# A change to a kernel

A Trainium2 kernel in Tile for eight cores. Each change is traced through the code before it is run; then its result is given, and at the end why.

## The kernel

This version passes the check below. Lines that stand in the diff are not repeated here, as marked.

~~~python
import numpy as np
import concourse.bass as bass
from concourse import mybir
from concourse.masks import make_identity
BF = mybir.dt.bfloat16
F32 = mybir.dt.float32
FR = mybir.dt.float32r
AF = mybir.ActivationFunctionType
OP = mybir.AluOpType
AX = mybir.AxisListType
ALL = [list(range(8))]
NP = 77
LNEXP, GELU = "natural_log_exp_and_others", "gelu_and_others"
def input_shard_spec():
    e = ("core_a", "core_b", "hbm")
    return {
        "x": ("core_a", ("core_b", "hbm"), None),
        "cond_1024": ("core_a", None),
        "ctx_1024": ("core_a", None, None),
        "L0_ffn_w_gate": (e, None, None),
        "L0_ffn_w_up": (e, None, None),
        "L0_ffn_w_down": (e, None, None),
    }
def kernel(tc, ins, outs):
    nc = tc.nc
    V, A, G, T, S = nc.vector, nc.scalar, nc.gpsimd, nc.tensor, nc.sync
    out = outs[0]
    X = lambda n: ins["L0_xcond_" + n].ap()
    W = lambda n: ins["L0_ffn_" + n].ap()
    with tc.sbuf_pool(name="per", bufs=1) as P, tc.sbuf_pool(name="wk", bufs=2) as K, \
            tc.psum_pool(name="ps", bufs=2) as Q:
        every = [P.tile([128, 8, 768], BF, name=f"every{e}") for e in range(4)]
        stx = [P.tile([128, 8, 4], F32, name=f"stx{t}") for t in range(3)]
# ... lines 34 to 80 stand in the diff
    for c in range(2):
# ... lines 82 to 87 stand in the diff
    mat(S, "shg", W("sh_gate"))
# ... lines 89 to 106 stand in the diff
    V.memset(mhalf[:], -0.5)
    epst = P.tile([128, 1], F32, name="epst")
    V.memset(epst[:], 1e-5)
# ... lines 110 to 115 stand in the diff
    def rsq(src, np_, name, scale=1.0):
        n = src.shape[1]
        l = K.tile([128, n], F32, name=name + "l")
        r = K.tile([128, n], F32, name=name + "r")
# ... lines 120 to 268 stand in the diff
            T.transpose(tp[:, b * 128:(b + 1) * 128], wnat[:, e, b * 128:(b + 1) * 128], idb[:])
        return tp
    def expert_out(e, tp):
        mine = P.tile([128, 768], BF, name=f"mine{e}")
        A.copy(out=mine[:], in_=tp[:])
        cc.remote_dma_broadcast_einops(every[e][:], mine[:], remote_sem=cc.sems[e], repeat="R p f -> S p R f")
        cc.wait_inc(cc.sems[e], 16, acquire=[every[e][:]])
    def shared_in(i):
        tp = bank("O", [128, 2, 256], BF)
        for c in range(2):
            for o in range(2):
                T.transpose(tp[:, c, o * 128:(o + 1) * 128], raw[["shg", "shu", "shd"][i]][:, o, c * 128:(c + 1) * 128],
                            idb[:])
        return tp
    def shared_out(i, tp):
        A.copy(out=sh[:, i], in_=tp[:])
    def gate_in():
        gps = bank("O", [128, 2, 32], BF)
        for c in range(2):
            T.transpose(gps[:, c], gwn[:, c * 128:(c + 1) * 128], idb[:32, :32])
        return gps
    def warm(n):
# ... lines 291 to 324 stand in the diff
            nm = K.tile([NP, 2], F32, name="nm")
            for m in range(2):
                V.tensor_tensor_reduce(out=ls[:, m], in0=lg[m][:], in1=Rb[:NP], scale=1.0, scalar=-3.0e38,
                                       op0=OP.mult, op1=OP.max, accum_out=nm[:, m:m + 1])
                V.tensor_scalar(out=st[:NP, m:m + 1], in0=nm[:, m:m + 1], scalar1=-1.0, scalar2=None, op0=OP.mult)
                A.activation(out=e[:, m], in_=ls[:, m], func=AF.Exp, bias=st[:NP, m:m + 1], scale=1.0,
                             accum_out=st[:NP, 2 + m:3 + m])
            cc.remote_dma_broadcast_einops(stx[t][:], st[:], remote_sem=cc.sems[4 + t], repeat="R p f -> S p R f")
            cc.wait_inc(cc.sems[4 + t], 16, acquire=[stx[t][:]])
# ... lines 334 to 342 stand in the diff
                nms.append((n_, mvs[j]))
            if t == 2:
                shared_out(0, ti[0])
            else:
                expert_out(2 * t, ti[0])
            grp = stx[t][:NP, bass.ds(off, 4), :]
            d = K.tile([NP, 2, 4], F32, name="d")
            for c in range(2):
                V.tensor_scalar(out=d[:, c], in0=grp[:, :, c], scalar1=st[:NP, c:c + 1], scalar2=-80.0,
                                op0=OP.subtract, op1=OP.max)
            w = K.tile([NP, 2, 4], F32, name="w")
            A.activation(out=w[:], in_=d[:], func=AF.Exp, scale=-1.0)
            if t == 2:
                shared_out(1, ti[1])
                t2 = shared_in(2)
                shared_out(2, t2)
                t3 = gate_in()
                A.copy(out=gwT[:], in_=t3[:])
            else:
                expert_out(2 * t + 1, ti[1])
            ws = K.tile([NP, 2, 4], F32, name="ws")
            Ss = K.tile([NP, 2], F32, name="Ss")
            for c in range(2):
                V.scalar_tensor_tensor(out=ws[:, c], in0=w[:, c], scalar=1.0, in1=grp[:, :, 2 + c],
                                       op0=OP.mult, op1=OP.mult, accum_out=Ss[:, c:c + 1])
            V.reciprocal(out=Ss[:], in_=Ss[:])
            fVU = K.tile([NP, 2, 258], FR, name="fVU")
            for m in range(2):
                V.tensor_scalar(out=fVU[:, m], in0=VU[:, m], scalar1=Ss[:, m:m + 1], scalar2=None, op0=OP.mult)
            A.preload_act_table_set(GELU)
            for j in J:
                for m in range(2):
                    T.matmul(up[j][:], lhsT=e[:, m, j * 128:(j + 1) * 128], rhs=fVU[:, m], start=False, stop=(m == 1))
            sn, np_, gT = [], [], []
            for j in J:
                rd = K.tile([128, 1], F32, name=f"rd{j}")
                V.reciprocal(out=rd[:], in_=up[j][:, 256:257])
                q = K.tile([128, 256], F32, name=f"sn{j}")
                V.scalar_tensor_tensor(out=q[:], in0=up[j][:, 0:256], scalar=rd[:], in1=s[j][:], op0=OP.mult,
                                       op1=OP.add)
                sn.append(q)
                np_.append(flip(bank, T, q, idf))
            rms = []
            warm(2)
            for j in J:
                jk = K.tile([128, 256], F32, name=f"jk{j}")
                m2 = K.tile([128, 1], F32, name=f"m2{j}")
                A.activation(out=jk[:], in_=sn[j][:], func=AF.Square, bias=nms[j][0][:], scale=1.0, accum_out=m2[:])
                v2 = K.tile([128, 1], F32, name=f"v2{j}")
                G.tensor_scalar(out=v2[:], in0=m2[:], scalar1=1.0 / 256, scalar2=1e-5, op0=OP.mult, op1=OP.add)
                rm = K.tile([128, 1], F32, name=f"rm{j}")
                G.tensor_tensor(out=rm[:], in0=v2[:], in1=mhalf[:], op=OP.pow)
                rms.append(rm)
            op = []
            nT = K.tile([128, 2, 256], FR, name="nT")
            for j in J:
                V.tensor_copy(out=nT[:, :, j * 128:(j + 1) * 128], in_=np_[j][:])
            hp = [bank("B", [128, 256]) for o in range(2)]
            rp = bank("O", [128, 2, 128])
            Rm = K.tile([128, 256], F32, name="Rm")
            for o in range(2):
                for c in range(2):
                    T.matmul(hp[o][:], lhsT=w1g[:, c, o * 128:(o + 1) * 128], rhs=nT[:, c],
                             start=(c == 0), stop=(c == 1))
                if o == 0:
                    for j in J:
                        T.transpose(rp[:, j], rms[j][:, 0:1].to_broadcast([128, 128]), idf[:])
            warm(2)
            A.copy(out=Rm[:], in_=rp[:].rearrange("p j k -> p (j k)"))
            for o in range(2):
                hh = K.tile([128, 256], F32, name="hh")
                V.tensor_tensor(out=hh[:], in0=hp[o][:], in1=Rm[:], op=OP.mult)
                gT.append(K.tile([128, 256], FR, name=f"gT{o}"))
# ... lines 416 to 422 stand in the diff
                for j in J:
                    T.matmul(op[j][:], lhsT=gT[c][:, j * 128:(j + 1) * 128], rhs=w2c[:, c], start=False, stop=(c == 1))
            warm(7)
            for j in J:
                s3.append(K.tile([128, 256], F32, name=f"s3{j}"))
                V.scalar_tensor_tensor(out=s3[j][:], in0=sn[j][:], scalar=nms[j][1][:, 0:1], in1=op[j][:],
                                       op0=OP.subtract, op1=OP.add)
                a.append(K.tile([128, 256], F32, name=f"a{j}"))
                G.tensor_tensor(out=a[j][:], in0=s3[j][:], in1=gp_b[:], op=OP.mult)
            mv3.append(mstat(s3[0][:], "lp0"))
            m3 = K.tile([128, 1], F32, name="m3")
            jk = K.tile([128, 256], F32, name="jk1")
            A.activation(out=jk[:], in_=s3[1][:], func=AF.Square, accum_out=m3[:])
            r3.append(rsq(mv3[0][:, 1:2], 128, "lp0"))
            r3.append(rsq(m3[:], 128, "lp1", scale=1.0 / 256))
            for j in J:
# ... lines 439 to 453 stand in the diff
        for c in range(2):
            T.transpose(tp[:, c], h[:, c * 128:(c + 1) * 128], idf[:])
        hi = P.tile([128, 2, 128], BF, name=f"hi{j}")
        lo = P.tile([128, 2, 128], BF, name=f"lo{j}")
        A.copy(out=hi[:], in_=tp[:])
        V.tensor_tensor(out=lo[:], in0=tp[:], in1=hi[:], op=OP.subtract)
        hTs.append((hi, lo))
    A.preload_act_table(AF.Silu)
    for j in J:
        rl = bank("B", [128, 32])
        for i, a in enumerate(hTs[j]):
            for c in range(2):
                T.matmul(rl[:], lhsT=a[:, c], rhs=gwT[:, c], start=(i + c == 0), stop=(i + c == 2))
        combs.append(route(K, P, V, A, rl, gb_b, tie, j))
    for j in J:
        hT, cb = hTs[j][0], combs[j]
        o = bank("O", [128, 256])
        gps = bank("A", [128, 2, 128])
        ups = bank("B", [128, 2, 128])
        for w_, ps in ((0, gps), (1, ups)):
            for q in range(2):
                for c in range(2):
                    T.matmul(ps[:, q], lhsT=sh[:, w_, c, q * 128:(q + 1) * 128], rhs=hT[:, c],
                             start=(c == 0), stop=(c == 1))
        sg = K.tile([128, 2, 128], BF, name="ssg")
        A.activation(out=sg[:], in_=gps[:], func=AF.Silu)
        ac = K.tile([128, 2, 128], BF, name="sac")
        V.tensor_tensor(out=ac[:], in0=ups[:], in1=sg[:], op=OP.mult)
        for q in range(2):
            T.matmul(o[:], lhsT=ac[:, q], rhs=sh[:, 2, q], start=(q == 0), stop=False)
        for b in range(8):
            ex = [(el, r) for el in range(4) for r in range(8)][b * 4:b * 4 + 4]
            cps = bank("C", [128, 4, 128])
            gps = bank("A", [128, 4, 128])
            ups = bank("B", [128, 4, 128])
            for k, (el, r) in enumerate(ex):
                ee = r * 4 + el
                T.matmul(cps[:, k], lhsT=cb[:, ee:ee + 1].to_broadcast([128, 128]), rhs=idb[:],
                         start=True, stop=True)
            for ps, base in ((ups, 256), (gps, 0)):
                for k, (el, r) in enumerate(ex):
                    for c in range(2):
                        T.matmul(ps[:, k], lhsT=every[el][:, r, base + c * 128:base + (c + 1) * 128],
                                 rhs=hT[:, c], start=(c == 0), stop=(c == 1))
            sg = K.tile([128, 4, 128], BF, name="sg")
            cs = K.tile([128, 4, 128], BF, name="cs")
            uc = K.tile([128, 4, 128], BF, name="uc")
            ac = K.tile([128, 4, 128], BF, name="ac")
            A.copy(out=cs[:], in_=cps[:])
            V.tensor_tensor(out=uc[:], in0=ups[:], in1=cs[:], op=OP.mult)
            A.activation(out=sg[:], in_=gps[:], func=AF.Silu)
            V.tensor_tensor(out=ac[:], in0=uc[:], in1=sg[:], op=OP.mult)
            for k, (el, r) in enumerate(ex):
                T.matmul(o[:], lhsT=ac[:, k], rhs=every[el][:, r, 512:768], start=False, stop=(b == 7 and k == 3))
        y = P.tile([128, 256], BF, name=f"y{j}")
        V.tensor_tensor(out=y[:], in0=o[:], in1=x2[j][:], op=OP.add)
        cc.remote_dma_broadcast_einops(yall[j][:], y[:], remote_sem=cc.sems[7 + j], repeat="R p f -> S p R f")
        cc.wait_inc(cc.sems[7 + j], 16, acquire=[yall[j][:]])
        S.dma_start(
            out=out[:, :, :].flatten_outer_dims().rearrange("(r p j) d -> p r j d", p=128, j=2)[:, :, j, :],
            in_=yall[j][:])
def flip(bank, T, z, idf):
    tp = bank("A", [128, 2, 128])
    for c in range(2):
        T.transpose(tp[:, c], z[:, c * 128:(c + 1) * 128], idf[:])
    return tp
def spread(bank, T, r, idf):
    rp = bank("O", [128, 128])
    T.transpose(rp[:], r[:, 0:1].to_broadcast([128, 128]), idf[:])
    return rp
def route(K, P, V, A, rl, gb_b, tie, j):
    th = K.tile([128, 32], F32, name="th")
    A.activation(out=th[:], in_=rl[:], func=AF.Tanh, scale=0.5)
    sc = K.tile([128, 32], F32, name="sc")
    V.tensor_scalar(out=sc[:], in0=th[:], scalar1=0.5, scalar2=0.5, op0=OP.mult, op1=OP.add)
    sb = K.tile([128, 8, 2, 2], F32, name="sb")
    V.tensor_tensor(out=sb[:].rearrange("p a b c -> p (a b c)"), in0=sc[:], in1=gb_b[:], op=OP.add)
    m = K.tile([128, 8, 2], F32, name="gm")
    sm = K.tile([128, 8, 2], F32, name="gsm")
    V.tensor_tensor(out=m[:], in0=sb[:, :, :, 0], in1=sb[:, :, :, 1], op=OP.max)
    V.tensor_tensor(out=sm[:], in0=sb[:, :, :, 0], in1=sb[:, :, :, 1], op=OP.add)
    g1 = K.tile([128, 8], F32, name="g1")
    g2 = K.tile([128, 8], F32, name="g2")
    V.tensor_tensor(out=g1[:], in0=m[:, :, 0], in1=m[:, :, 1], op=OP.add)
    V.tensor_tensor(out=g2[:], in0=sm[:, :, 0], in1=sm[:, :, 1], op=OP.max)
    V.tensor_tensor(out=g1[:], in0=g1[:], in1=g2[:], op=OP.max)
    t8 = K.tile([128, 8], F32, name="t8")
    V.max(out=t8[:], in_=g1[:])
    mk = K.tile([128, 8, 4], F32, name="mk")
    V.scalar_tensor_tensor(out=mk[:], in0=g1[:].unsqueeze(2).to_broadcast([128, 8, 4]), scalar=t8[:, 3:4],
                           in1=sb[:].rearrange("p a b c -> p a (b c)"), op0=OP.is_ge, op1=OP.mult)
    mf = mk[:].rearrange("p a b -> p (a b)")
    V.tensor_tensor(out=mf, in0=mf, in1=tie[:], op=OP.add)
    e8 = K.tile([128, 8], F32, name="e8")
    V.max(out=e8[:], in_=mf)
    w = K.tile([128, 32], F32, name="rw")
    sw = K.tile([128, 1], F32, name="sw")
    V.scalar_tensor_tensor(out=w[:], in0=mf, scalar=e8[:, 7:8], in1=sc[:], op0=OP.is_ge, op1=OP.mult,
                           accum_out=sw[:])
    V.tensor_scalar(out=sw[:], in0=sw[:], scalar1=1e-20, scalar2=None, op0=OP.add)
    V.reciprocal(out=sw[:], in_=sw[:])
    cb = P.tile([128, 32], BF, name=f"cb{j}")
    V.tensor_scalar(out=cb[:], in0=w[:], scalar1=sw[:], scalar2=2.5, op0=OP.mult, op1=OP.mult)
    return cb
~~~

## The check

Each version is built for the chip and then run in the instruction-level simulator with its race detector on. The run must end, and the outputs must be finite and agree with the reference within bounds. A version can fail by a data race, a semaphore race, a deadlock, NaN or inf, wrong values, a read of memory that it has not written, or a refusal by the build. The simulator fills memory that was never written with NaN and refuses most reads of bytes that still belong to an earlier tile. Tile gives a tile its slot at its first write; tiles of one tag take their slots in the order in which the code first writes them, while other ready work may be reordered; a deadlock over slots is found when the kernel is built.

## Change 1, to the kernel above

~~~diff
--- before.py
+++ after.py
@@ -34,47 +34,54 @@
         yall = [P.tile([128, 8, 256], BF, name=f"yall{j}") for j in range(2)]
         with tc.collective(replica_groups=ALL, sems=9,
                            shared_outs=[t[:] for t in every + stx + yall]) as cc:
-            with tc.manual_schedule(engines={mybir.EngineType.Activation}):
-                body(tc, nc, V, A, G, T, S, ins, out, X, W, P, K, Q, every, stx, yall, cc)
+            ET = mybir.EngineType
+            with tc.manual_schedule(engines={ET.Activation}):
+                with tc.manual_schedule(engines={ET.PE, ET.DVE}):
+                    r = body(tc, nc, V, A, G, T, S, ins, out, X, W, P, K, Q, every, stx, yall, cc)
+                ffn(tc, nc, V, A, G, T, S, out, P, K, every, yall, cc, *r)
 def body(tc, nc, V, A, G, T, S, ins, out, X, W, P, K, Q, every, stx, yall, cc):
     pid = V.partition_id()
     off = nc.s_assert_le((pid >> 2) << 2, 4)
     def bank(tag, shape, dt=F32):
         return Q.tile(shape, dt, tag=tag, name=tag)
+    raw = {}
+    def vec(eng, t, i, n):
+        eng.dma_start(out=t[i:i + 1, :], in_=X(n).unsqueeze(0))
+    def mat(eng, name, src):
+        t = P.tile([128, 2, 256], BF, name="raw_" + name)
+        eng.dma_start(out=t[:], in_=src.rearrange("(c p) j -> p c j", p=128))
+        raw[name] = t
+    def bcast(eng, name, src):
+        t = P.tile([128, src.shape[-1]], BF, name="bc_" + name)
+        eng.dma_start(out=t[:], in_=src.partition_broadcast(128))
+        return t
     ctx = P.tile([NP, 2, 256], BF, name="ctx")
     S.dma_start(out=ctx[:], in_=ins["ctx_1024"].ap()[0].rearrange("(p j) d -> p j d", j=2))
     x = P.tile([128, 2, 256], BF, name="x")
     A.dma_start(out=x[:], in_=ins["x"].ap()[0].rearrange("(p j) d -> p j d", j=2))
-    raw = {}
-    def mat(eng, name, src):
-        t = P.tile([128, 2, 256], BF, name="raw_" + name)
-        eng.dma_start(out=t[:], in_=src.rearrange("(c p) j -> p c j", p=128))
-        raw[name] = t
-    VA = ["lnkv_g", "lnkv_b", "bk", "lnq_g"]
-    VB = ["bv", "lnm_g", "lnm_b", "b1"]
-    vecs = [P.tile([4, 256], BF, name=f"vecs{i}") for i in range(2)]
-    for i, n in enumerate(VA):
-        G.dma_start(out=vecs[0][i:i + 1, :], in_=X(n).unsqueeze(0))
-    def bcast(eng, name, src):
-        t = P.tile([128, src.shape[-1]], BF, name="bc_" + name)
-        eng.dma_start(out=t[:], in_=src.partition_broadcast(128))
-        return t
+    VN = [["lnkv_g", "lnkv_b"], ["bk", "bv"], ["lnm_g", "lnm_b", "b1"]]
+    vecs = [P.tile([len(v), 256], BF, name=f"vecs{i}") for i, v in enumerate(VN)]
+    for i, n in enumerate(VN[0]):
+        vec(S, vecs[0], i, n)
+    ls_b = bcast(S, "ls", X("q_logsig")[0, 0])
     mat(S, "wk", X("wk"))
-    mat(A, "wq", X("wq"))
-    ls_b = bcast(S, "ls", X("q_logsig")[0, 0])
+    mat(S, "wq", X("wq"))
     mu_b = bcast(S, "mu", X("q_mu")[0, 0])
+    for i, n in enumerate(VN[1]):
+        vec(S, vecs[1], i, n)
+    lq_b = bcast(S, "lq", X("lnq_g"))
     mat(S, "wv", X("wv"))
     mat(S, "wu", X("wu"))
-    for i, n in enumerate(VB):
-        G.dma_start(out=vecs[1][i:i + 1, :], in_=X(n).unsqueeze(0))
+    idf = P.tile([128, 128], F32, name="idf")
+    make_identity(nc, idf[:])
+    for i, n in enumerate(VN[2]):
+        vec(G, vecs[2], i, n)
     rows = P.tile([1, 3, 256], BF, name="rows")
     G.dma_start(out=rows[:, 0], in_=X("bu").unsqueeze(0))
     G.dma_start(out=rows[:, 1], in_=X("b2").unsqueeze(0))
     G.dma_start(out=rows[:, 2], in_=ins["cond_1024"].ap())
     mat(S, "w1", X("w1"))
     mat(S, "w2", X("w2"))
-    gp_b = bcast(S, "gp", X("lnp_g"))
-    bp_b = bcast(S, "bp", X("lnp_b"))
     wnat = P.tile([128, 4, 768], BF, name="wnat")
     S.dma_start(out=wnat[:, :, 0:256], in_=W("w_gate").rearrange("e i h -> i e h"))
     S.dma_start(out=wnat[:, :, 256:512], in_=W("w_up").rearrange("e i h -> i e h"))
@@ -82,6 +89,8 @@
         S.dma_start(
             out=wnat[:, :, 512 + c * 128:640 + c * 128],
             in_=W("w_down")[:, c * 128:(c + 1) * 128, :].rearrange("e h i -> h e i"))
+    gp_b = bcast(S, "gp", X("lnp_g"))
+    bp_b = bcast(S, "bp", X("lnp_b"))
     gwn = P.tile([32, 256], BF, name="gwn")
     S.dma_start(out=gwn[:], in_=W("gate_w"))
     gb_b = bcast(S, "gb", W("gate_bias"))
@@ -89,18 +98,12 @@
     mat(S, "shu", W("sh_up"))
     mat(S, "shd", W("sh_down"))
     A.preload_act_table_set(LNEXP)
-    idb = P.tile([128, 128], BF, name="idb")
-    make_identity(nc, idb[:])
-    idf = P.tile([128, 128], F32, name="idf")
-    make_identity(nc, idf[:])
-    ones = P.tile([1, 128], BF, name="ones")
-    V.memset(ones[:], 1.0)
-    onesr = P.tile([1, 128], FR, name="onesr")
-    V.tensor_copy(out=onesr[:], in_=ones[:])
     one77 = P.tile([128, 128], F32, name="one77")
     V.memset(one77[:], 1.0)
-    one77r = P.tile([NP, 128], FR, name="one77r")
-    V.tensor_copy(out=one77r[:], in_=one77[:NP])
+    onesr = P.tile([1, 128], FR, name="onesr")
+    V.tensor_copy(out=onesr[:], in_=one77[:1])
+    eps77 = P.tile([NP, 128], FR, name="eps77")
+    V.tensor_scalar(out=eps77[:], in0=one77[:NP], scalar1=1e-8, scalar2=None, op0=OP.mult)
     mean_r = P.tile([128, 128], FR, name="mean_r")
     V.tensor_scalar(out=mean_r[:], in0=one77[:], scalar1=1.0 / 256, scalar2=None, op0=OP.mult)
     mhalf = P.tile([128, 1], F32, name="mhalf")
@@ -110,6 +113,11 @@
     stl = [P.tile([128, 4], F32, name=f"st{t}") for t in range(3)]
     for t in stl:
         V.memset(t[:], 0.0)
+    VU = P.tile([NP, 2, 258], FR, name="VU")
+    for m in range(2):
+        V.tensor_copy(out=VU[:, m, 256:258], in_=one77[:NP, 0:2])
+    idb = P.tile([128, 128], BF, name="idb")
+    V.tensor_copy(out=idb[:], in_=idf[:])
     tie = P.tile([128, 32], F32, name="tie")
     G.iota(tie[:], pattern=[[1, 32]], base=0, channel_multiplier=0, allow_small_or_imprecise_dtypes=True)
     G.tensor_scalar(out=tie[:], in0=tie[:], scalar1=-1e-30, scalar2=None, op0=OP.mult)
@@ -120,149 +128,170 @@
         A.activation(out=l[:np_], in_=src, func=AF.Ln, bias=epst[:np_], scale=scale)
         A.activation(out=r[:np_], in_=l[:np_], func=AF.Exp, scale=-0.5)
         return r
-    def stats(s, np_, name):
+    def bn(s, np_, name):
         st = K.tile([128, 6], F32, name=name + "st")
+        V.bn_stats(out=st[:np_], in_=s)
+        return st
+    def agg(st, np_, name):
         mv = K.tile([128, 2], F32, name=name + "mv")
-        V.bn_stats(out=st[:np_], in_=s)
         V.bn_aggr(out=mv[:np_], in_=st[:np_])
-        return mv, rsq(mv[:np_, 1:2], np_, name)
+        return mv
     def mstat(s, name):
-        st = K.tile([128, 6], F32, name=name + "st")
-        mv = K.tile([128, 2], F32, name=name + "mv")
-        V.bn_stats(out=st[:], in_=s)
-        V.bn_aggr(out=mv[:], in_=st[:])
-        return mv
-    def norm(dst, s, mean, r, np_):
-        V.tensor_scalar(out=dst, in0=s, scalar1=mean, scalar2=r[:np_], op0=OP.subtract, op1=OP.mult)
-    zc = [P.tile([NP, 256], F32, name=f"zc{j}") for j in range(2)]
-    for j in range(2):
-        mv, r = stats(ctx[:, j], NP, f"lc{j}")
-        norm(zc[j][:], ctx[:, j], mv[:NP, 0:1], r, NP)
+        return agg(bn(s, 128, name), 128, name)
+    J = range(2)
+    cst = [bn(ctx[:, j], NP, f"lc{j}") for j in J]
+    cmv = [agg(cst[j], NP, f"lc{j}") for j in J]
+    cr_ = [rsq(cmv[j][:NP, 1:2], NP, f"lc{j}") for j in J]
     E_b = P.tile([128, 256], F32, name="E_b")
     A.activation(out=E_b[:], in_=ls_b[:], func=AF.Exp)
+    xst = [bn(x[:, j], 128, f"lx{j}") for j in J]
+    zc = [P.tile([NP, 256], F32, name=f"zc{j}") for j in J]
+    for j in J:
+        V.tensor_scalar(out=zc[j][:], in0=ctx[:, j], scalar1=cmv[j][:NP, 0:1], scalar2=cr_[j][:NP],
+                        op0=OP.subtract, op1=OP.mult)
+    xmv = [agg(xst[j], 128, f"lx{j}") for j in J]
+    xr = [rsq(xmv[j][:, 1:2], 128, f"lx{j}") for j in J]
+    wr = {}
+    def conv(name):
+        t = P.tile([128, 2, 256], FR, name="r_" + name)
+        A.copy(out=t[:], in_=raw[name][:])
+        wr[name] = t
+    vcol = [P.tile([128, 2, len(v)], F32, name=f"vcol{i}") for i, v in enumerate(VN)]
+    def columns(i):
+        n = len(VN[i])
+        vps = bank("O", [128, 2, 4], BF)
+        for c in range(2):
+            T.transpose(vps[:, c, 0:n], vecs[i][:, c * 128:(c + 1) * 128], idb[:n, :n])
+        V.tensor_copy(out=vcol[i][:], in_=vps[:, :, 0:n])
+    def col(n, c):
+        i = [i for i in range(3) if n in VN[i]][0]
+        k = VN[i].index(n)
+        return vcol[i][:, c, k:k + 1]
+    columns(0)
+    N2 = 2 * NP
+    xps = [bank("B", [128, 2, NP]) for c in range(2)]
+    for c in range(2):
+        for j in J:
+            T.transpose(xps[c][:, j], zc[j][:, c * 128:(c + 1) * 128], idf[:NP, :NP])
+    a0 = []
+    for j in J:
+        a = K.tile([128, 256], F32, name=f"a{j}")
+        V.scalar_tensor_tensor(out=a[:], in0=x[:, j], scalar=xmv[j][:, 0:1], in1=E_b[:], op0=OP.subtract, op1=OP.mult)
+        a0.append(a)
+    conv("wk")
+    xinT = P.tile([128, 2, N2], FR, name="xinT")
+    V.tensor_scalar(out=xinT[:, 0], in0=xps[0][:].rearrange("p j n -> p (j n)"),
+                    scalar1=col("lnkv_g", 0), scalar2=col("lnkv_b", 0), op0=OP.mult, op1=OP.add)
+    A.activation(out=xinT[:, 1], in_=xps[1][:].rearrange("p j n -> p (j n)"), func=AF.Identity,
+                 scale=col("lnkv_g", 1), bias=col("lnkv_b", 1))
     s = [None, None]
-    for j in range(2):
-        mv, r = stats(x[:, j], 128, f"lx{j}")
-        a = K.tile([128, 256], F32, name=f"a{j}")
-        V.scalar_tensor_tensor(out=a[:], in0=x[:, j], scalar=mv[:, 0:1], in1=E_b[:], op0=OP.subtract, op1=OP.mult)
+    for j in J:
         s[j] = K.tile([128, 256], F32, name=f"s{j}")
-        V.scalar_tensor_tensor(out=s[j][:], in0=a[:], scalar=r[:], in1=mu_b[:], op0=OP.mult, op1=OP.add)
-    vcol = []
-    for i in range(2):
-        vps = bank("A", [128, 2, 4], BF)
-        t = P.tile([128, 2, 4], F32, name=f"vcol{i}")
-        for c in range(2):
-            T.transpose(vps[:, c], vecs[i][:, c * 128:(c + 1) * 128], idb[:4, :4])
-        V.tensor_copy(out=t[:], in_=vps[:])
-        vcol.append(t)
-    def col(n, c):
-        i = 0 if n in VA else 1
-        k = (VA if i == 0 else VB).index(n)
-        return vcol[i][:, c, k:k + 1]
-    lg16 = P.tile([128, 2], F32, name="lg16")
-    V.tensor_scalar(out=lg16[:], in0=vcol[0][:, :, 3], scalar1=16.0, scalar2=None, op0=OP.mult)
-    N2 = 2 * NP
-    xinT = P.tile([128, 2, N2], FR, name="xinT")
-    for c in range(2):
-        xps = bank("B", [128, 2, NP])
-        for j in range(2):
-            T.transpose(xps[:, j], zc[j][:, c * 128:(c + 1) * 128], idf[:NP, :NP])
-        V.tensor_scalar(out=xinT[:, c], in0=xps[:].rearrange("p j n -> p (j n)"),
-                        scalar1=col("lnkv_g", c), scalar2=col("lnkv_b", c), op0=OP.mult, op1=OP.add)
-    wr = {}
-    def conv(name, eng):
-        t = P.tile([128, 2, 256], FR, name="r_" + name)
-        if eng is A:
-            A.copy(out=t[:], in_=raw[name][:])
-        else:
-            eng.tensor_copy(out=t[:], in_=raw[name][:])
-        wr[name] = t
-    conv("wk", A)
+        V.scalar_tensor_tensor(out=s[j][:], in0=a0[j][:], scalar=xr[j][:], in1=mu_b[:], op0=OP.mult, op1=OP.add)
     wqp = bank("C", [128, 2, 256], BF)
     for c in range(2):
         for d in range(2):
             T.transpose(wqp[:, c, d * 128:(d + 1) * 128], raw["wq"][:, d, c * 128:(c + 1) * 128], idb[:])
+    columns(1)
+    kps = [bank("O", [128, N2]) for o in range(2)]
+    for o in range(2):
+        for c in range(2):
+            T.matmul(kps[o][:], lhsT=wr["wk"][:, c, o * 128:(o + 1) * 128], rhs=xinT[:, c],
+                     start=(c == 0), stop=(c == 1))
+    wqg = P.tile([128, 2, 256], F32, name="wqg")
+    wqs = P.tile([128, 2], F32, name="wqs")
     wqT = P.tile([128, 2, 256], FR, name="wqT")
-    A.copy(out=wqT[:], in_=wqp[:])
-    def proj(w, rhs, name, fin):
-        t = P.tile([128, 2, N2], FR, name=name)
-        for o in range(2):
-            ps = bank("A", [128, N2])
-            for c in range(2):
-                T.matmul(ps[:], lhsT=w[:, c, o * 128:(o + 1) * 128], rhs=rhs[:, c],
-                         start=(c == 0), stop=(c == 1))
-            fin(t[:, o], ps[:], o)
-        return t
-    addb = lambda n: (lambda d, s, o: V.tensor_scalar(out=d, in0=s, scalar1=col(n, o), scalar2=None, op0=OP.add))
-    kT = proj(wr["wk"], xinT, "kT", addb("bk"))
-    Au = P.tile([128, 2, N2], FR, name="Au")
+    for c in range(2):
+        V.tensor_tensor_reduce(out=wqg[:, c], in0=wqp[:, c], in1=lq_b[:], scale=16.0, scalar=0.0,
+                               op0=OP.mult, op1=OP.add, accum_out=wqs[:, c:c + 1])
+    V.tensor_scalar(out=wqs[:], in0=wqs[:], scalar1=-1.0 / 256, scalar2=None, op0=OP.mult)
+    for c in range(2):
+        A.activation(out=wqT[:, c], in_=wqg[:, c], func=AF.Identity, bias=wqs[:, c:c + 1], scale=1.0)
+    kT = P.tile([128, 2, N2], FR, name="kT")
+    A.activation(out=kT[:, 0], in_=kps[0][:], func=AF.Identity, bias=col("bk", 0), scale=1.0)
+    V.tensor_scalar(out=kT[:, 1], in0=kps[1][:], scalar1=col("bk", 1), scalar2=None, op0=OP.add)
+    class Stage:
+        pass
+    def stage_a(logits):
+        g = Stage()
+        g.Rb = K.tile([128, 256], F32, name="Rb")
+        g.sT = [K.tile([128, 2, 128], FR, name=f"sT{j}") for j in J]
+        g.mvs = [mstat(s[j][:], f"lq{j}") for j in J]
+        sp = [flip(bank, T, s[j], idf) for j in J]
+        rr = []
+        for j in J:
+            A.copy(out=g.sT[j][:], in_=sp[j][:])
+            rr.append(rsq(g.mvs[j][:, 1:2], 128, f"lq{j}"))
+        rp = []
+        logits(g, [(0, 0), (0, 1)])
+        rp.append(spread(bank, T, rr[0], idf))
+        logits(g, [(1, 0)])
+        rp.append(spread(bank, T, rr[1], idf))
+        logits(g, [(1, 1)])
+        for j in J:
+            A.copy(out=g.Rb[:, j * 128:(j + 1) * 128], in_=rp[j][:])
+        return g
+    ga = stage_a(lambda g, l: None)
+    conv("wv")
+    Am = P.tile([128, 2, N2], FR, name="Am")
+    aps = [bank("C", [128, N2]) for o in range(2)]
     for o in range(2):
-        ps = bank("A", [128, N2])
-        for c in range(2):
-            T.matmul(ps[:], lhsT=wqT[:, c, o * 128:(o + 1) * 128], rhs=kT[:, c], start=(c == 0), stop=(c == 1))
-        V.tensor_scalar(out=Au[:, o], in0=ps[:], scalar1=lg16[:, o:o + 1], scalar2=None, op0=OP.mult)
-    mps = bank("B", [128, N2])
-    for c in range(2):
-        T.matmul(mps[:], lhsT=mean_r[:], rhs=Au[:, c], start=(c == 0), stop=(c == 1))
-    Am = P.tile([128, 2, N2], FR, name="Am")
-    for o in range(2):
-        V.tensor_tensor(out=Am[:, o], in0=Au[:, o], in1=mps[:], op=OP.subtract)
-    VU = P.tile([NP, 2, 258], F32, name="VU")
-    eVU = P.tile([NP, 2, 258], FR, name="eVU")
-    G.memset(VU[:, :, 256:258], 1.0)
+        for c in range(2):
+            T.matmul(aps[o][:], lhsT=wqT[:, c, o * 128:(o + 1) * 128], rhs=kT[:, c], start=(c == 0), stop=(c == 1))
+    V.tensor_copy(out=Am[:, 0], in_=aps[0][:])
+    A.copy(out=Am[:, 1], in_=aps[1][:])
+    def center(dst, src, np_, name, eng):
+        mv = agg(bn(src, np_, name), np_, name)
+        eng.tensor_scalar(out=dst, in0=src, scalar1=mv[:np_, 0:1], scalar2=None, op0=OP.subtract)
     w1g = P.tile([128, 2, 256], FR, name="w1g")
     b1p = P.tile([128, 2], F32, name="b1p")
+    wuc = P.tile([128, 2, 256], FR, name="wuc")
     w2c = P.tile([128, 2, 256], FR, name="w2c")
-    crow = P.tile([1, 256], FR, name="crow")
+    crow = P.tile([1, 2, 256], FR, name="crow")
     def prep_values():
-        conv("wv", G)
-        conv("wu", G)
-        vT = proj(wr["wv"], xinT, "vT", addb("bv"))
+        for c in range(2):
+            center(wuc[:, c], raw["wu"][:, c], 128, f"wu{c}", V)
+        cr = P.tile([1, 2, 256], F32, name="cr")
+        V.tensor_tensor(out=cr[:, 1], in0=rows[:, 1], in1=rows[:, 2], op=OP.add)
+        center(crow[:, 0], rows[:, 0], 1, "cr0", V)
+        center(crow[:, 1], cr[:, 1], 1, "cr1", V)
+        vT = P.tile([128, 2, N2], FR, name="vT")
+        vps = [bank("C", [128, N2]) for o in range(2)]
+        for o in range(2):
+            for c in range(2):
+                T.matmul(vps[o][:], lhsT=wr["wv"][:, c, o * 128:(o + 1) * 128], rhs=xinT[:, c],
+                         start=(c == 0), stop=(c == 1))
+        for o in range(2):
+            A.activation(out=vT[:, o], in_=vps[o][:], func=AF.Identity, bias=col("bv", o), scale=1.0)
         for m in range(2):
             ps = bank("O", [NP, 256])
-            T.matmul(ps[:], lhsT=ones[:, :NP], rhs=rows[:, 0], start=True, stop=False)
-            for c in range(2):
-                T.matmul(ps[:], lhsT=vT[:, c, m * NP:(m + 1) * NP], rhs=wr["wu"][:, c], start=False, stop=(c == 1))
-            st = K.tile([128, 6], F32, name="vst")
-            mv = K.tile([128, 2], F32, name="vmv")
-            V.bn_stats(out=st[:NP], in_=ps[:])
-            V.bn_aggr(out=mv[:NP], in_=st[:NP])
-            V.tensor_scalar(out=VU[:, m, 0:256], in0=ps[:], scalar1=mv[:NP, 0:1], scalar2=None, op0=OP.subtract)
-            G.tensor_scalar(out=eVU[:, m], in0=VU[:, m], scalar1=1e-8, scalar2=None, op0=OP.mult)
+            T.matmul(ps[:], lhsT=onesr[:, :NP], rhs=crow[:, 0], start=True, stop=False)
+            for c in range(2):
+                T.matmul(ps[:], lhsT=vT[:, c, m * NP:(m + 1) * NP], rhs=wuc[:, c], start=False, stop=(c == 1))
+            A.copy(out=VU[:, m, 0:256], in_=ps[:])
     def prep_mlp():
+        for c in range(2):
+            center(w2c[:, c], raw["w2"][:, c], 128, f"w2{c}", V)
+        columns(2)
         w1u = P.tile([128, 2, 256], FR, name="w1u")
         for c in range(2):
-            G.tensor_scalar(out=w1u[:, c], in0=raw["w1"][:, c], scalar1=col("lnm_g", c), scalar2=None, op0=OP.mult)
+            A.activation(out=w1u[:, c], in_=raw["w1"][:, c], func=AF.Copy, scale=col("lnm_g", c))
         mp = bank("O", [128, 256])
         for c in range(2):
             T.matmul(mp[:], lhsT=mean_r[:], rhs=w1u[:, c], start=(c == 0), stop=(c == 1))
         for c in range(2):
             V.tensor_tensor(out=w1g[:, c], in0=w1u[:, c], in1=mp[:], op=OP.subtract)
         lmb = P.tile([128, 2], BF, name="lmb")
-        V.tensor_copy(out=lmb[:], in_=vcol[1][:, :, 2])
+        V.tensor_copy(out=lmb[:], in_=vcol[2][:, :, 1])
         bps = bank("O", [128, 2])
         for o in range(2):
             for c in range(2):
                 T.matmul(bps[:, o:o + 1], lhsT=raw["w1"][:, c, o * 128:(o + 1) * 128], rhs=lmb[:, c:c + 1],
                          start=(c == 0), stop=(c == 1))
-        V.tensor_tensor(out=b1p[:], in0=bps[:], in1=vcol[1][:, :, 3], op=OP.add)
-        for c in range(2):
-            st = K.tile([128, 6], F32, name="vst")
-            mv = K.tile([128, 2], F32, name="vmv")
-            V.bn_stats(out=st[:], in_=raw["w2"][:, c])
-            V.bn_aggr(out=mv[:], in_=st[:])
-            G.tensor_scalar(out=w2c[:, c], in0=raw["w2"][:, c], scalar1=mv[:, 0:1], scalar2=None, op0=OP.subtract)
-        cr = P.tile([1, 256], F32, name="cr")
-        G.tensor_tensor(out=cr[:], in0=rows[:, 1], in1=rows[:, 2], op=OP.add)
-        st = K.tile([128, 6], F32, name="vst")
-        mv = K.tile([128, 2], F32, name="vmv")
-        V.bn_stats(out=st[:1], in_=cr[:])
-        V.bn_aggr(out=mv[:1], in_=st[:1])
-        G.tensor_scalar(out=crow[:], in0=cr[:], scalar1=mv[:1, 0:1], scalar2=None, op0=OP.subtract)
+        V.tensor_tensor(out=b1p[:], in0=bps[:], in1=vcol[2][:, :, 2], op=OP.add)
     sh = P.tile([128, 3, 2, 256], BF, name="sh")
     gwT = P.tile([128, 2, 32], BF, name="gwT")
     Bx = [P.tile([128, 256], F32, name=f"Bx{j}") for j in range(2)]
-    J = range(2)
     def expert_in(e):
         tp = bank("O", [128, 768], BF)
         for b in range(6):
@@ -291,34 +320,25 @@
         ps = bank("A", [128, 512])
         for _ in range(n):
             T.matmul(ps[:], lhsT=idb[:], rhs=raw["wk"][:].rearrange("p c j -> p (c j)"), start=True, stop=True)
-    prep_values()
-    prep_mlp()
-    for j in J:
-        G.tensor_tensor(out=Bx[j][:], in0=x[:, j], in1=bp_b[:], op=OP.add)
     def attention():
         for t in range(3):
             nms = []
-            Rb = K.tile([128, 256], F32, name="Rb")
-            sT = [K.tile([128, 2, 128], FR, name=f"sT{j}") for j in J]
             lg = [bank("B", [NP, 256]) for m in range(2)]
-            def logits(j, m):
-                for c in range(2):
-                    T.matmul(lg[m][:, j * 128:(j + 1) * 128], lhsT=Am[:, c, m * NP:(m + 1) * NP], rhs=sT[j][:, c],
-                             start=(c == 0), stop=(c == 1))
-            mvs = [mstat(s[j][:], f"lq{j}") for j in J]
-            sp = [flip(bank, T, s[j], idf) for j in J]
-            rr = []
-            for j in J:
-                A.copy(out=sT[j][:], in_=sp[j][:])
-                rr.append(rsq(mvs[j][:, 1:2], 128, f"lq{j}"))
-            for m in range(2):
-                logits(0, m)
-            rp = [spread(bank, T, rr[0], idf)]
-            logits(1, 0)
-            rp.append(spread(bank, T, rr[1], idf))
-            logits(1, 1)
-            for j in J:
-                A.copy(out=Rb[:, j * 128:(j + 1) * 128], in_=rp[j][:])
+            def logits(g, l):
+                for j, m in l:
+                    for c in range(2):
+                        T.matmul(lg[m][:, j * 128:(j + 1) * 128], lhsT=Am[:, c, m * NP:(m + 1) * NP],
+                                 rhs=g.sT[j][:, c], start=(c == 0), stop=(c == 1))
+            if t == 0:
+                g, _ = ga, logits(ga, [(0, 0), (1, 0), (0, 1), (1, 1)])
+            else:
+                g = stage_a(logits)
+            Rb, mvs = g.Rb, g.mvs
+            if t == 0:
+                prep_values()
+            elif t == 1:
+                for j in J:
+                    G.tensor_tensor(out=Bx[j][:], in0=x[:, j], in1=bp_b[:], op=OP.add)
             st = stl[t]
             e = K.tile([NP, 2, 256], FR, name="e")
             ls = K.tile([NP, 2, 256], F32, name="ls")
@@ -334,9 +354,12 @@
             up = [bank("C", [128, 258]) for j in J]
             for j in J:
                 for m in range(2):
-                    T.matmul(up[j][:], lhsT=one77r[:], rhs=eVU[:, m], start=(m == 0), stop=False)
+                    T.matmul(up[j][:], lhsT=eps77[:], rhs=VU[:, m], start=(m == 0), stop=False)
+            if t == 0:
+                prep_mlp()
             ti = [expert_in(2 * t), expert_in(2 * t + 1)] if t < 2 else [shared_in(0), shared_in(1)]
-            warm(6)
+            if t:
+                warm(6)
             for j in J:
                 n_ = K.tile([128, 1], F32, name=f"nms{j}")
                 V.tensor_scalar(out=n_[:], in0=mvs[j][:, 0:1], scalar1=-1.0, scalar2=None, op0=OP.mult)
@@ -416,7 +439,7 @@
                 A.activation(out=gT[o][:], in_=hh[:], func=AF.Gelu, bias=b1p[:, o:o + 1], scale=1.0)
             for j in J:
                 op.append(bank("C", [128, 256]))
-                T.matmul(op[j][:], lhsT=onesr[:], rhs=crow[:], start=True, stop=False)
+                T.matmul(op[j][:], lhsT=onesr[:], rhs=crow[:, 1], start=True, stop=False)
             A.preload_act_table_set(LNEXP)
             s3, mv3, r3, a = [], [], [], []
             for c in range(2):
@@ -439,15 +462,17 @@
                 s[j] = K.tile([128, 256], F32, name=f"s{j}")
                 V.scalar_tensor_tensor(out=s[j][:], in0=a[j][:], scalar=r3[j][:], in1=(bp_b if t < 2 else Bx[j])[:],
                                        op0=OP.mult, op1=OP.add)
-    ET = mybir.EngineType
-    with tc.manual_schedule(engines={ET.PE, ET.DVE}):
-        attention()
+    attention()
+    return s, idf, idb, gb_b, tie, sh, gwT, rsq, agg, bn, bank
+def ffn(tc, nc, V, A, G, T, S, out, P, K, every, yall, cc, s, idf, idb, gb_b, tie, sh, gwT, rsq, agg, bn, bank):
+    J = range(2)
     x2 = s
     hTs, combs, hs = [], [], []
     for j in J:
-        mv, r = stats(x2[j][:], 128, f"lh{j}")
+        mv = agg(bn(x2[j][:], 128, f"lh{j}"), 128, f"lh{j}")
+        r = rsq(mv[:, 1:2], 128, f"lh{j}")
         h = K.tile([128, 256], F32, name=f"z{j}")
-        norm(h[:], x2[j][:], mv[:, 0:1], r, 128)
+        V.tensor_scalar(out=h[:], in0=x2[j][:], scalar1=mv[:, 0:1], scalar2=r[:], op0=OP.subtract, op1=OP.mult)
         hs.append(h)
     for j, h in enumerate(hs):
         tp = bank("A", [128, 2, 128])
~~~

### Trace

1. Hunks in order.
   - The first nests `body` in `manual_schedule` for PE and DVE and moves the tail into `ffn`.
   - Loads: the vectors become three tiles `vecs0..2` of 2, 2 and 3 rows, `lnq_g` becomes a broadcast `lq_b`, and several loads move to `S`.
   - Constants: `idb` is copied from `idf`; `ones` and `one77r` go, `eps77` comes, and `VU` becomes FR with columns 256:258 set early.
   - Setup: `bn`/`agg`/`center`, `columns(i)` on tag O, `kps` on O, `aps` on C, folded `wqT`, and `stage_a`.
   - Attention: `ga` is computed before the loop, `prep_values` and `prep_mlp` move into t=0, and `warm(6)` is skipped at t=0.
   - `crow` grows to [1, 2, 256]; `ffn` takes eleven returned names.

2. Names. `return s, idf, idb, gb_b, tie, sh, gwT, rsq, agg, bn, bank` matches the parameter tail `s, idf, idb, gb_b, tie, sh, gwT, rsq, agg, bn, bank` one for one. `ffn` also uses `P, K, every, yall, cc, out, S`, all passed, and defines `J`. Removed `stats` and `norm` have their uses in `ffn` replaced. `wr["wu"]` has no reader left, since the value matmul uses `wuc`. `wr["wv"]` is set by `conv("wv")` before `prep_values`. No dangling name remains.

3. Vector columns. `VN[1]` is bk, bv, so `col("bk", 0)` is `vcol[1][:, 0, 0:1]`. `VN[2]` is lnm_g, lnm_b, b1: `lmb` reads index 1 and `b1p` adds index 2, both right. `columns(2)` runs inside `prep_mlp` before either read, and before `col("lnm_g", c)`.

4. Is the three-wide BF transpose harmful? The output is `vps[:, c, 0:3]` in a row of four 2-byte slots, so c=0 starts at byte 0 and c=1 at byte 8. The Trainium skill's PSUM page says 2-byte transposes write in pairs and an odd count zeroes the next half-word. That is slot 3 or slot 7, and the only reader is `vps[:, :, 0:n]`. The pad never overlaps the other chunk. A builder objection to an odd width is not shown in any printed line.

5. Query fold. `wqp[p, c, :]` holds wq transposed: partition is the output feature, free axis the input feature. `tensor_tensor_reduce` multiplies by `lq_b` along the input axis and by 16, and its sum lands in `wqs`. Times -1/256 and used as bias, it centres over the input features. Previously `Au` had the gain 16·g per input feature and lost its mean over that same axis through `mean_r`. Linear in kT, so the two agree. The reduce has one PSUM input and one SBUF input, so it is legal.

6. Values. Centring each row of wu over 256 outputs and centring bu gives the same result as removing the mean of the sum. `onesr[:, :NP]` is [1, 77] and `crow[:, 0]` is [1, 256], both FR. The tiny term was ones × (VU·1e-8); now it is (1e-8) × VU, with `eps77` [77, 128] and `VU[:, m]` [77, 258], both FR. Columns 256:258 are written by DVE from `one77`; `A.copy` fills 0:256 before the eps matmuls. `crow[:, 1]` is b2 + cond centred, and `op[j]` reads `crow[:, 1]`. `cr[:, 0]` is never written and never read.

7. Could the new in-order PE and DVE streams deadlock over slots? Two slots per tag; a tile's last reader should come before the third first write.
   - O: `columns(0)`, `columns(1)`, `kps[0]`, `kps[1]`. `columns(1)` ends with its copy, but kps reads stand after both kps are written; they fill exactly two slots, and both vps were read earlier. Then spread ×2 in `ga`, after both kT writes. Both are read by `A.copy(out=g.Rb...)`. Then the two value banks, each copied by ACT; then `columns(2)`, `mp`, `bps`, each read before the next two; then two `expert_in`, read before `rp`.
   - C: wqp, aps[0], aps[1]. The third takes wqp's slot, whose two reductions precede it. Then vps ×2, after both Am copies; then up ×2 after vT.
   - B: xps ×2, then lg ×2 after both xinT writes.
   - A: flips ×2 read by the sT copies.

   One exception is the old order: `warm(2)` takes an A slot after both np_ flips and before `nT`. The `nT` copies on DVE need only the flips, and between them DVE has no instruction needing that warm matmul (the interposed work is on ACT and GpSimd). So DVE reaches `nT` and frees the slot.

8. Cross-engine waits in `ga`. PE: flips, then `spread(rr[0])`, which needs ACT's Ln and Exp after `A.copy(sT)`, which needs the flips. DVE's `mstat` needs `s`, built from `a0`, `xr`, `mu_b`. Every edge points backwards in code order. `ga` passes an empty lambda, so it needs no `Am`; the t=0 logits come after both Am writes.

9. PSUM sharing. `kps[0]` goes to ACT and `kps[1]` to DVE; these are separate tiles in separate banks. The same holds for aps and xps. Does the changed t=0 logits order damage sums? Pairs (j, m) run c=0 then c=1 contiguously within one column half, so the second half's `start` clears bits over a finished group and leaves its data. The up groups stay open across `prep_mlp`, but that uses only O.

10. Activation legality. `AF.Copy` with `scale=col("lnm_g", c)` is a [128,1] F32 pointer; the Trainium skill's ScalarE page lists scale as an immediate or per-partition pointer. Identity with pointer scale and bias is the same form. No new table set is needed for filler functions.

11. DMAs. Vectors move from G to S; S cannot cast. `lnp_g` and `q_logsig` of the same parameter group already loaded by `S` into BF tiles, so equal dtypes are consistent with the printed code, though the input declarations are not printed. Every P tile has its own name, so no bufs=1 slot is reused. Space changes by a few KiB.

12. K lifetimes. `a0`/`a1` are read by `s[j]` and reused later in the loop; `Rb`, `sT`, `lq` tiles from `ga` serve t=0, and one more set follows per round, within two slots. `Bx` is filled at t=1 and read at t=2.

13. Weighing. No step reached a fault. The riskiest new access is the in-order slot chain on tag O, closed by `V.tensor_copy(out=vcol[i][:], in_=vps[:, :, 0:n])` and the Rb copies standing before the next takers. Remaining doubt lies in FR rounding of the folded weights near routing ties and in the odd-width transpose. The forecast is that the version passes.

Verdict before the run: it passes the check (chance of passing: 77 in 100).

### Result

The version passed the check.

## Why change 1 passed

A near version deadlocked:

~~~text
concourse.bass_interp.DeadlockException: Deadlock detected!
Tile O_454 (needed by I-455, InstMatmult from kernel.py::164) is waiting for a slot of tag 'O' (without tag= or offset=, a tile's tag is its name) of pool 'ps' (bufs=2); all of that tag's slots are held by O_430, O_437.
If the tiles on a line above must be live at the same time, raise bufs= for their tag or give some of them another tag.
Core 0, ins I-456, InstMatmult from kernel.py::164 deadlocked waiting for instruction I-455, InstMatmult from kernel.py::164 to start in instruction I-456
[cut]
~~~

From that version to this one:

~~~diff
--- before.py
+++ after.py
@@ -356,8 +356,8 @@
                 for m in range(2):
                     T.matmul(up[j][:], lhsT=eps77[:], rhs=VU[:, m], start=(m == 0), stop=False)
-            ti = [expert_in(2 * t), expert_in(2 * t + 1)] if t < 2 else [shared_in(0), shared_in(1)]
             if t == 0:
                 prep_mlp()
-            else:
+            ti = [expert_in(2 * t), expert_in(2 * t + 1)] if t < 2 else [shared_in(0), shared_in(1)]
+            if t:
                 warm(6)
             for j in J:
~~~

It most easily breaks on tag O at t=0, where `prep_mlp()` and the two `expert_in` calls share two slots. `prep_mlp()` takes three O tiles: `vps` in `columns(2)`, `mp` and `bps`. Here it stands before `ti = [expert_in(2 * t), expert_in(2 * t + 1)]`, and its own DVE copy, subtract and add read those tiles. The expert tiles then take the freed slots, and `expert_out` copies both out before `rp` asks for one.

The near version has `ti` first. Counting from change 1's hunk header `+128`, line 164 is the `T.transpose` in `columns`; of its three calls only `columns(2)` comes after two other O tiles, so O_454 is its `vps`. Tiles of one tag are first written in code order, so the two held slots, O_430 and O_437, are the two O tiles taken last before it, the expert tiles. The experts are released only by `A.copy(out=mine[:], in_=tp[:])`, later in code. Activation is under `manual_schedule`, so that copy sits behind `A.activation(out=w1u[:, c], ... scale=col("lnm_g", c))`, which needs `vcol[2]`, which needs the blocked transpose. That closes the cycle.

The rule is in the message: a tile waits while all its tag's slots are held. That Activation follows code order is read from the code. The near version yields no program, so nothing of it reaches a chip.

The trace in hindsight. Step 7 decided it: its O list runs "`columns(2)`, `mp`, `bps`, each read before the next two; then two `expert_in`, read before `rp`", which is the printed order and the order that holds.

Step 13 is false where it says the O chain is "closed by" the `vcol` copy and the Rb copies. Both also stand in the near version, which deadlocked; the closing fact is that `prep_mlp()` precedes `ti`. Recounts of the other numbers hold: eleven returned names, bytes 0 and 8, pad slots 3 and 7.

Step 11 is too broad in "Vectors move from G to S": `vec(G, vecs[2], i, n)` leaves the third group on G. It also rested on input dtypes that are not printed. The result settles that doubt, and in the simulator, for the drawn inputs, the odd-width transpose and routing near ties as well; it settles none of these for the chip.

To carry over. When a helper that takes tiles of a two-slot tag is moved into a hand-ordered loop, check that no two tiles of that tag are already held whose release stands later in an in-order engine's code, behind work that needs the helper's result.
